# A change to a kernel

A Trainium2 kernel in raw Bass. Each change is traced through the code before it is run; then its result is given, and at the end why.

## The inputs

From the reference program:

~~~python
kernel_name = 'mk_conv_preact_d4_conv_nchw64_r2_cbf0e9'
~~~

The reference program's inputs, by name, type and shape:

~~~text
x: float32 [16, 32, 64, 64]
L0_conv_weight: float32 [32, 32, 6, 6]
L0_conv_bias: float32 [32]
L1_conv_offset_w: float32 [18, 32, 3, 3]
L1_conv_offset_b: float32 [18]
L1_conv_prelu_a: float32 [1]
L1_conv_dconv_w: float32 [32, 4, 3, 3]
L1_conv_dconv_b: float32 [32]
L2_conv_conv_w: float32 [4, 32, 32, 3, 3]
L2_conv_ds_w: float32 [32, 32, 1, 1]
L2_conv_bn_gamma: float32 [5, 32]
L2_conv_bn_beta: float32 [5, 32]
L2_conv_bn_mean: float32 [5, 32]
L2_conv_bn_var: float32 [5, 32]
L3_conv_W_conv: float32 [32, 32, 3, 3]
L3_conv_b_conv: float32 [32]
L3_conv_W_edge: float32 [32, 32]
L3_conv_W_att1: float32 [4, 32]
L3_conv_b_att1: float32 [4]
L3_conv_W_att2: float32 [32, 4]
L3_conv_b_att2: float32 [32]
~~~

## The kernel

This version passes the check below. Parts that the changes do not touch are left out, as marked.

~~~python
from contextlib import ExitStack
import concourse.bass as bass
from concourse import mybir
F32 = mybir.dt.float32
BF16 = mybir.dt.bfloat16
I32 = mybir.dt.int32
ALU = mybir.AluOpType
ACT = mybir.ActivationFunctionType
AX = mybir.AxisListType
N, C, H, W = 16, 32, 64, 64
STRIPS = 4
P = STRIPS * C
RS = H // STRIPS
PIX = RS * W
HALF = PIX // 2
PR, PW = RS + 2, W + 2
TAPS = 9
CORNERS = 4
FREQ = 6
TR, TC = RS // 4, W // 4
NT = TR * TC
SUB = PIX // 128
Q = STRIPS * SUB
OFFC = 2 * TAPS
PARTS = 8
JB = Q // PARTS
IDX = 4
# ... lines 28 to 38 stand in the diff
WQ = 4
WT = WIN // WQ
ROWS = 2 * PAIRS + WIN
# ... lines 42 to 48 left out
A_DVE = ["moments0", "spread0", "norm0", "freqs", "inverse", "x1", "moments1", "spread1", "norm1", "offsets_read",
         "index", "selectors", "weights", "hats"]
A_PE = (["mean0", "var0"] + [f"freq{a}" for a in range(FREQ)] + ["mean1", "var1", "offconva"]
        + [f"patch{j}" for j in PATCH_ORDER[0]] + ["offconvb"] + [f"patch{j}" for j in PATCH_ORDER[1]]
        + ["offsets", "coords"])
A_ACT = (["std0"] + [f"freq{a}" for a in range(FREQ)] + ["conv", "std1", "windows", "offconva"]
# ... lines 55 to 60 left out
         "std3", "edgea", "edgeb", "squeeze", "excite"]
V_BIAS0, V_BIASD, V_GAMMA, V_BETA, V_MEAN, V_VAR, V_BIAS3, V_ATT2 = 0, 1, 2, 7, 12, 17, 22, 23
NVEC = 24
# ... lines 64 to 72 stand in the diff
    return isinstance(n, int) and n == 0
class Events:
    def __init__(self, sem, names):
        self.sem, self.names = sem, names
    def at(self, n, name):
        return n * len(self.names) + self.names.index(name) + 1
class Chain:
    def __init__(self, eng, sem):
        self.eng, self.sem, self.n = eng, sem, 0
    def add(self, ins):
        self.n += 1
        ins.then_inc(self.sem, 1)
        return self.n
    def upto(self, n):
        self.eng.wait_ge(self.sem, n)
    def join(self):
        self.eng.wait_ge(self.sem, self.n)
    def step(self, ins):
        self.add(ins)
        self.join()
# ... lines 93 to 97 left out
def schedule(eng, chain, slot, prepare=None):
# ... lines 99 to 113 left out
def build(nc, x, w0, w1off, w1d, w2t, w2n, wds, w3t, w3e, watt1, watt2, vecs, off_bias, prelu_a, batt1, out):
    with ExitStack() as ctx:
        def sb(name, shape, dt=F32):
            return ctx.enter_context(nc.sbuf_tensor(name, shape, dt))
        def psum(name, shape):
            return ctx.enter_context(nc.psum_tensor(name, shape, F32))
# ... lines 120 to 129 stand in the diff
        one_col = sb("one_col", [P, 1])
        minus_row = sb("minus_row", [P, 1])
        group_mask = sb("group_mask", [P, 8])
        vec = sb("vec", [P, NVEC])
# ... lines 134 to 136 left out
        w_freq = sb("w_freq", [P, FREQ * FREQ, STRIPS, C])
        w_off = sb("w_off", [P, TAPS, STRIPS, OFFC])
        w_dconv = sb("w_dconv", [P, CHUNKS, 8, 4])
        w_dense = sb("w_dense", [P, DT, 8, 4])
# ... lines 141 to 151 left out
        x1_next = sb("x1_next", [P, PIX])
# ... lines 153 to 157 left out
        w_next = sb("w_next", [P, Q, GTAPS, CORNERS])
        idx_next = sb("idx_next", [P, Q * GTAPS], I32)
        bn_a = sb("bn_a", [P, 2, 6])
        mv_a = sb("mv_a", [P, 8])
        ring = [sb(f"ring{j}", [P, 2, gathers(j), PATCH]) for j in range(JB)]
        idx_part = sb("idx_part", [P, IDX, JB * GTAPS], I32)
        w_cur = sb("w_cur", [P, Q, GTAPS, CORNERS])
        row_in = [sb(f"row_in{b}", [P, PAIRS, HALF]) for b in range(2)]
        select = [sb(f"select{b}", [P, PAIRS, HALF]) for b in range(2)]
        col_hat = [sb(f"col_hat{b}", [P, WT, HALF]) for b in range(2)]
# ... lines 168 to 174 stand in the diff
        xn_c = sb("xn_c", [P, PR, PW])
        act_c = sb("act_c", [P, PR, PW], BF16)
# ... lines 177 to 181 left out
        pool_c = sb("pool_c", [P, 4])
        hidden = sb("hidden", [4, 1])
        attn = sb("attn", [P, 1])
        ps_a = psum("ps_a", [P, 2, HALF])
        ps_t = psum("ps_t", [P, HALF])
        ps_y = psum("ps_y", [P, HALF])
        ps_r = psum("ps_r", [P, 2, HALF])
        ps_c = psum("ps_c", [P, 2, HALF])
        w_freq_in = sem("w_freq_in")
        off_in = sem("off_in")
        vec_in = sem("vec_in")
# ... lines 193 to 202 left out
        a_dve, a_pe, a_act = Events(sem("a_dve"), A_DVE), Events(sem("a_pe"), A_PE), Events(sem("a_act"), A_ACT)
# ... lines 204 to 221 left out
        tile_weighed = sem("tile_weighed")
        dense_folded = sem("dense_folded")
# ... lines 224 to 231 stand in the diff
        c_flat = wino_c[:].rearrange("p r b c -> p (r b c)")
        t_flat = wino_t[:].rearrange("p a b -> p (a b)")
        v_flat = wino_v[:].rearrange("p a r b c -> p (a r b c)")
        wino_y = c_flat[:, 0:16 * NT].rearrange("p (w r t) -> p w r t", w=4, r=4)
        off_rows = c_flat[0:STRIPS * OFFC, 0:PIX]
        windows = v_flat[:, 0:2 * (PIX + W)].rearrange("p (d x) -> p d x", d=2)
        assert 8 * Q * TAPS == FREQ * FREQ * NT
        off_t, cell = (t_flat[:, i * 2 * Q * TAPS:(i + 1) * 2 * Q * TAPS].rearrange("p (d q k) -> p d q k", d=2, k=TAPS)
                       for i in range(2))
# ... lines 241 to 248 stand in the diff
        zeros = values[:, 0, 0, 0:4].rearrange("p k c -> p (k c)")
        inner_a = xn_a[:, 1:RS + 1, 1:W + 1]
        inner_c = xn_c[:, 1:RS + 1, 1:W + 1]
        inner_act = act_c[:, 1:RS + 1, 1:W + 1]
        def rows(t):
            return t.rearrange("p (r w) -> p r w", w=W)
        raw = work_c[:].rearrange("p s f -> p (s f)")
        raw0 = stage[:].rearrange("p q k c -> p (q k c)")[:, 0:FREQ * FREQ * C]
# ... lines 257 to 274 left out
        def _(sp):
# ... lines 276 to 285 left out
            def halo(t, done):
                sp.dma_start(t[C:P, 0, 1:W + 1], t[0:P - C, RS, 1:W + 1]).then_inc(done, 16)
                sp.dma_start(t[0:P - C, RS + 1, 1:W + 1], t[C:P, 1, 1:W + 1]).then_inc(done, 16)
# ... lines 289 to 306 left out
            def load_rows(n, s):
                g, e = divmod(s, DT)
                lo, cols = dense_tap(e) * (H * W) + g * HALF, dense_cols(e)
                part = coord_table[bass.ds((n % 2) * ROWS, ROWS), lo:lo + cols]
# ... lines 311 to 318 left out
            def load_cols(n, s):
                g, e = divmod(s, DT)
                lo, cols = dense_tap(e) * (H * W) + g * HALF, dense_cols(e)
                part = coord_table[bass.ds((n % 2) * ROWS, ROWS), lo:lo + cols]
# ... lines 323 to 339 left out
            def a(n, s):
                if s == 0 and not known_zero(n):
                    sp.wait_ge(a_dve.sem, a_dve.at(n - 1, "x1"))
                    load_x(n)
                if s == 3:
                    sp.wait_ge(a_dve.sem, a_dve.at(n, "norm0"))
                    halo(xn_a, halo_a)
                    if known_zero(n):
                        load_later()
                if s == 18:
                    sp.wait_ge(a_dve.sem, a_dve.at(n, "norm1"))
                    halo(xn_a, halo_a)
                if s in (20, 22):
                    r = (s - 20) // 2
                    sp.wait_ge(a_act.sem, a_act.at(n, f"patch{PATCH_ORDER[r][-1]}"))
                    sp.dma_start(table[bass.ds((n % 2) * (H * W), H * W), :].rearrange("(q r p) f -> r p q f", r=2, p=P)[r],
                                 stage[:].rearrange("p q k c -> p q (k c)")).then_inc(table_out, 16)
                if s == 28:
                    sp.wait_ge(a_dve.sem, a_dve.at(n, "hats"))
                    sp.dma_start(coord_table[bass.ds((n % 2) * ROWS, ROWS), :].rearrange("r (a p) -> a r p", p=P),
                                 coords_t).then_inc(coords_out, 16)
                    load_image(n)
            def c(n, s):
                if s == 4:
                    sp.wait_ge(c_dve.sem, c_dve.at(n, "norm2"))
                    halo(xn_c, halo_c)
                if s in (8, 11, 14):
                    sp.wait_ge(c_dve.sem, c_dve.at(n, f"relu{(s - 8) // 3}"))
                    halo(act_c, halo_c)
                if s == 21:
                    sp.wait_ge(c_dve.sem, c_dve.at(n, "norm3"))
                    halo(xn_c, halo_c)
                if s == 26:
                    sp.wait_ge(c_dve.sem, c_dve.at(n, "out"))
                    for k in range(STRIPS):
                        sp.dma_start(out[bass.ds(n, 1), :, k * RS:(k + 1) * RS, :].rearrange("n c r w -> (n c) (r w)"),
                                     y_out[k * C:(k + 1) * C, :]).then_inc(out_stored, 16)
            def slot(n, s):
                if live(n + (s + 1) // SLOTS):
# ... lines 379 to 388 stand in the diff
        @block.gpsimd
        def _(pool):
# ... lines 391 to 394 left out
            chain.step(nc.gpsimd.memset(same_channel[:], 0.0))
            nc.gpsimd.affine_select(out=ident[:], in_=zeros, compare_op=ALU.not_equal, fill=1.0, base=0,
                                    pattern=[[-1, P]], channel_multiplier=1).then_inc(idents_ready, 1)
            sc = same_channel[:].rearrange("p (s c) -> p s c", c=C)
            for s in range(STRIPS):
                chain.step(nc.gpsimd.affine_select(out=sc, in_=sc, compare_op=ALU.not_equal, fill=1.0 / STRIPS,
                                                   base=-s * C, pattern=[[0, STRIPS], [-1, C]], channel_multiplier=1))
            nc.gpsimd.memset(eps_col[:], EPS).then_inc(idents_ready, 1)
# ... lines 403 to 409 stand in the diff
                chain.step(nc.gpsimd.iota(minus_row[ps], pattern=[[0, 1]], base=0, channel_multiplier=-1,
                                          allow_small_or_imprecise_dtypes=True))
# ... lines 412 to 418 left out
            with pool.Fori(0, N) as n:
                with pool.Fori(0, PARTS // IDX) as quad:
                    pool.wait_ge(table_out, n * 32 + 32)
                    for h in range(IDX):
                        pool.wait_ge(idx_placed, n * PARTS + quad * IDX + (h + 1))
                        for j in range(JB):
                            pool.wait_ge(weighted, freed)
                            pool.reg_add(freed, freed, 1)
                            for k in range(gathers(j)):
# ... lines 428 to 431 left out
                                ).then_inc(gathered[(h % 2) * JB + j], 16)
        @block.scalar
        def _(act):
# ... lines 435 to 437 left out
            for s in range(STRIPS):
                ps = slice(s * C, (s + 1) * C)
                nc.scalar.copy(w_freq[ps, :, s, :], raw0[ps, :].rearrange("p (f o) -> p f o", o=C)).then_inc(prep_act, 1)
            act.wait_ge(idents_ready, 2)
            act.wait_ge(vec_in, 16 * (2 * STRIPS + 1))
            nc.scalar.activation(prep_small[:, 0:5], vec[:, V_VAR:V_VAR + 5], ACT.Sqrt, bias=eps_col[:]
                                 ).then_inc(prep_act, 1)
            def prepare_rest():
                act.wait_ge(prep_pe, 1)
                nc.scalar.copy(w_down[:], ps_c[:, 0, 0:P]).then_inc(prep_act, 1)
# ... lines 448 to 454 stand in the diff
                act.wait_ge(row_in_in[s % 2], (n * (SLOTS // 2) + s // 2 + 1) * 32)
                if not known_zero(n) or s >= 2:
                    act.wait_ge(rows_made, (u - 1) * WT)
                sel = select[s % 2][:, :, 0:cols]
                nc.scalar.activation(sel, row_in[s % 2][:, :, 0:cols], ACT.Abs, bias=minus_row[:]).then_inc(row_in_read, 1)
                act.wait_ge(row_in_read, u + 1)
                nc.scalar.activation(sel, sel, ACT.Relu, bias=one_col[:], scale=-1.0).then_inc(select_made, 1)
            def place_image(n):
                act.wait_ge(image_in, (n + 1) * (16 * 2 * PAIRS))
                if not known_zero(n):
                    act.wait_ge(rows_made, n * (SLOTS * WT))
                last = PAIRS * WIN * C - 2 * C
                nc.scalar.copy(image_flat[:, 0:last], image_next[:, 0:last]).then_inc(image_ready, 1)
                nc.scalar.copy(image_flat[0:H, last:], image_next[0:H, last:]).then_inc(image_ready, 1)
            def turn(n, g, k):
                part = n * PARTS + g
                act.wait_ge(turned, part * CHUNKS + (k + 1))
# ... lines 472 to 492 stand in the diff
                    nc.scalar.activation(mv_a[:, 4:5], ps_a[:, 0, 1:2], ACT.Sqrt, bias=eps_col[:]).then_inc(a_act.sem, 1)
                if s in (10, 11):
                    for f in range(3 * (s - 10), 3 * (s - 9)):
                        act.wait_ge(a_pe.sem, a_pe.at(n, f"freq{f}"))
                        nc.scalar.copy(wino_m[:, f, :], ps_a[:, f % 2, 0:FREQ * NT]).then_inc(a_act.sem, 1)
                if s == 16:
                    act.wait_ge(a_dve.sem, a_dve.at(n, "inverse"))
                    dst = x1_next[:].rearrange("p (t r c w) -> p w r t c", t=TR, r=4, c=TC, w=4)
                    src = wino_y.rearrange("p w r (t c) -> p w r t c", c=TC)
                    for y in range(4):
                        if y == 3:
                            chain.join()
                        ins = nc.scalar.activation(dst[:, y], src[:, y], ACT.Identity, bias=vec[:, V_BIAS0:V_BIAS0 + 1])
                        if y < 3:
                            chain.add(ins)
                    ins.then_inc(a_act.sem, 1)
                if s == 18:
                    act.wait_ge(a_pe.sem, a_pe.at(n, "var1"))
                    nc.scalar.activation(mv_a[:, 4:5], ps_a[:, 0, 1:2], ACT.Sqrt, bias=eps_col[:]).then_inc(a_act.sem, 1)
                if s == 19:
                    act.wait_ge(halo_a, n * 64 + 64)
                    act.wait_ge(a_dve.sem, a_dve.at(n, "norm1"))
# ... lines 515 to 524 left out
                if s == 25:
                    act.wait_ge(a_dve.sem, a_dve.at(n, "index"))
                    place(n, 0)
                    place(n, 1)
                if s == 26:
                    act.wait_ge(a_pe.sem, a_pe.at(n, "coords"))
                    nc.scalar.copy(turned_in.rearrange("p d s -> p (d s)"), ps_a[:, 0, 0:3 * P]).then_inc(a_act.sem, 1)
            def off_rows_of(n, h):
                act.wait_ge(a_pe.sem, a_pe.at(n, "offconv" + "ab"[h]))
                nc.scalar.activation(off_rows[:, h * HALF:(h + 1) * HALF], ps_a[0:STRIPS * OFFC, 0], ACT.Identity,
                                     bias=offb[:]).then_inc(a_act.sem, 1)
# ... lines 536 to 546 left out
            def affine_half(n, name, i, h):
                act.wait_ge(c_pe.sem, c_pe.at(n, name + "ab"[h]))
                nc.scalar.activation(t_c[:, h * HALF:(h + 1) * HALF] if i < 4 else t_d[:, h * HALF:(h + 1) * HALF],
                                     ps_c[:, h], ACT.Identity, bias=bn_bias[:, i:i + 1],
                                     scale=bn_scale[:, i:i + 1]).then_inc(c_act.sem, 1)
            def c(n, s):
                if s == 4:
                    act.wait_ge(c_pe.sem, c_pe.at(n, "var2"))
                    nc.scalar.activation(mv_c[:, 4:5], ps_c[:, 0, 1:2], ACT.Sqrt, bias=eps_col[:]).then_inc(c_act.sem, 1)
                if s in (5, 6):
                    if s == 5:
                        act.wait_ge(out_stored, (n + 1) * (16 * STRIPS))
                    affine_half(n, "conv0", 0, s - 5)
                if s == 7:
                    affine(n, "down", 4)
                if s in (9, 12, 15):
                    affine(n, f"conv{s // 3 - 2}", s // 3 - 2)
                if s == 21:
                    act.wait_ge(c_pe.sem, c_pe.at(n, "var3"))
                    nc.scalar.activation(mv_c[:, 4:5], ps_c[:, 0, 1:2], ACT.Sqrt, bias=eps_col[:]).then_inc(c_act.sem, 1)
                if s in (23, 24):
                    h = s - 23
                    act.wait_ge(c_pe.sem, c_pe.at(n, "edge" + "ab"[h]))
                    nc.scalar.activation(t_c[:, h * HALF:(h + 1) * HALF], ps_c[:, h], ACT.Identity, bias=bias3[:],
                                         accum_out=pool_c[:, h:h + 1]).then_inc(c_act.sem, 1)
                if s == 25:
                    act.wait_ge(c_pe.sem, c_pe.at(n, "squeeze"))
                    nc.scalar.activation(hidden[:], ps_c[0:4, 0, 0:1], ACT.Relu, bias=b_att1[:],
                                         scale=1.0 / (H * W)).then_inc(c_act.sem, 1)
                    act.wait_ge(c_pe.sem, c_pe.at(n, "excite"))
                    nc.scalar.activation(attn[:], ps_c[:, 1, 0:1], ACT.Sigmoid, bias=vec[:, V_ATT2:V_ATT2 + 1]
                                         ).then_inc(c_act.sem, 1)
            def slot(n, s):
                g, e = divmod(s, DT)
                before = (n, g - 1) if g > 0 else (n - 1, PARTS - 1)
                if s == 0 and live(n):
                    place_image(n)
                if live(n + (s + 1) // SLOTS):
                    make_select(n + (s + 1) // SLOTS, (s + 1) % SLOTS)
                if e == 0:
# ... lines 587 to 602 stand in the diff
            v = nc.vector
            chain = Chain(dve, dve_chain)
# ... lines 605 to 608 left out
            chain.join()
# ... lines 610 to 612 left out
            def prepare_rest():
# ... lines 614 to 643 left out
                for s in range(STRIPS):
                    ps = slice(s * C, (s + 1) * C)
# ... lines 646 to 656 left out
                for s in range(STRIPS):
                    ps = slice(s * C, (s + 1) * C)
# ... lines 659 to 687 left out
            stt = v.scalar_tensor_tensor
# ... lines 689 to 721 left out
            def a(n, s):
                cols = [xn_a[:, :, j:j + 4 * TC - 3:4] for j in range(FREQ)]
# ... lines 724 to 754 left out
                if s == 9:
                    chain.join()
                    sums(rws, temps(TR * FREQ * TC, FREQ * TC),
                               [wino_v[:, a_].rearrange("p r b c -> p r (b c)") for a_ in range(FREQ)]).then_inc(a_dve.sem, 1)
                if s == 12:
                    dve.wait_ge(a_act.sem, a_act.at(n, f"freq{FREQ - 1}"))
# ... lines 761 to 767 left out
                if s == 15:
                    chain.join()
                    inverse_tail(my, temps(4 * NT, NT), y).then_inc(a_dve.sem, 1)
                if s == 16:
                    dve.wait_ge(a_act.sem, a_act.at(n, "conv"))
                    v.tensor_tensor(x1_next[:], x1_next[:], x0[:], ALU.add).then_inc(a_dve.sem, 1)
                    dve.wait_ge(a_dve.sem, a_dve.at(n, "x1"))
                    moments(x1_next, bn_a, mv_a, a_dve.sem)
# ... lines 776 to 781 left out
                if s == 23:
                    dve.wait_ge(a_pe.sem, a_pe.at(n, "offsets"))
                    for h in range(2):
                        for d in range(2):
                            if h * 2 + d == 3:
                                chain.join()
                            src = ps_a[:, h, 0:4 * STRIPS * OFFC].rearrange("p (j s d k) -> p j s d k", j=4, s=STRIPS, d=2)
                            dst = off[:, d].rearrange("p (s j) k -> p j s k", j=SUB)[:, 4 * h:4 * h + 4]
                            ins = v.tensor_copy(dst, src[:, :, :, d, :])
                            if h * 2 + d < 3:
                                chain.add(ins)
                    ins.then_inc(a_dve.sem, 1)
                    dve.wait_ge(vec_in, 16 * (2 * STRIPS + 1))
                    dve.wait_ge(a_dve.sem, a_dve.at(n, "offsets_read"))
# ... lines 796 to 802 stand in the diff
                    chain.step(v.tensor_scalar(t_, o_, ROUND, ROUND, ALU.add, ALU.subtract))
                    chain.step(v.tensor_tensor(c_, t_, o_, ALU.is_gt))
                    chain.step(v.tensor_tensor(c_, t_, c_, ALU.subtract))
                    chain.step(v.tensor_scalar(c_, c_, 0.0, float(H - 1), ALU.max, ALU.min))
                    chain.step(stt(hat[:, 0, 0], cell[:, 0], float(W), cell[:, 1], ALU.mult, ALU.add))
                    if not known_zero(n):
                        dve.wait_ge(idx_placed, n * PARTS)
                    chain.step(v.tensor_scalar(idx_next[:].rearrange("p (q k) -> p q k", k=GTAPS),
                                               hat[:, 0, 0, :, 0:GTAPS], base_row[:], None, ALU.add))
# ... lines 812 to 824 stand in the diff
                    lo = hat[:, 0].rearrange("p d q k -> p (d q k)")
                    hi = hat[:, 1].rearrange("p d q k -> p (d q k)")
                    chain.add(v.tensor_scalar(hi, t_, 0.0, None, ALU.max))
                    chain.step(v.tensor_scalar(lo, t_, -1.0, 1.0, ALU.mult, ALU.add))
                    chain.step(stt(lo, t_, 1.0, lo, ALU.add, ALU.min))
                    for i in range(CORNERS):
                        if i == CORNERS - 1:
                            chain.join()
                        ins = v.tensor_tensor(w_next[:, :, :, i], hat[:, i // 2, 0, :, 0:GTAPS],
# ... lines 834 to 836 left out
                    ins.then_inc(a_dve.sem, 1)
# ... lines 838 to 846 left out
                if s == 28:
# ... lines 848 to 853 left out
                    v.tensor_scalar(coords_t[:, 2 * PAIRS:], coords_t[:, 2 * PAIRS:], 1.0, 1.0, ALU.min, ALU.subtract
                                    ).then_inc(a_dve.sem, 1)
            def add_conv(n):
                dve.wait_ge(conv_saved, (n + 1) * PARTS)
                v.tensor_tensor(x2[:], conv_out[:], x1_cur[:], ALU.add).then_inc(x2_ready, 1)
            def weigh_tile(n, s, t):
                tile, cols = (n * SLOTS + s) * WT + t, dense_cols(s % DT)
                if t == 0:
                    dve.wait_ge(col_hat_in[s % 2], (n * (SLOTS // 2) + s // 2 + 1) * (16 * WQ))
                dve.wait_ge(rows_made, tile + 1)
                hat_t = col_hat[s % 2][:, t, 0:cols]
                v.tensor_tensor(hat_t, ps_r[:, (s + t) % 2, 0:cols], hat_t, ALU.mult).then_inc(tile_weighed, 1)
            def gathered_tile(g, j):
                return ring[j][:, g % 2]
            def weigh_corners(n, g, j):
# ... lines 869 to 875 stand in the diff
                tile = gathered_tile(g, j)
                return chain.add(v.tensor_tensor(tile[:, :, 0:2 * C], tile[:, :, 0:2 * C], tile[:, :, 2 * C:], ALU.add))
            def add_columns(n, g, j):
                part, tile = n * PARTS + g, gathered_tile(g, j)
                if not known_zero(n) or g >= 2:
                    dve.wait_ge(turned, (part - 1) * CHUNKS)
                v.tensor_tensor(values[:, g % 2, j, 0:gathers(j), :], tile[:, :, 0:C], tile[:, :, C:2 * C], ALU.add
# ... lines 883 to 889 stand in the diff
                        dve.wait_ge(weighted, m * Q + RING)
                    chain.step(v.tensor_copy(w_cur[:], w_next[:]))
                if live(n):
                    weigh_tile(n, s, 0)
                if live(m):
                    k = weigh_corners(m, g, j)
                if live(n):
                    weigh_tile(n, s, 1)
                if live(m):
                    chain.upto(k)
                    k = add_rows(g, j)
                if live(n):
                    weigh_tile(n, s, 2)
# ... lines 903 to 908 stand in the diff
                chain.add(v.tensor_scalar(t, t, M, M, ALU.add, ALU.subtract))
            def to_relu(dst, state, tmp):
                chain.step(v.tensor_scalar(tmp, state, HT_SCALE / RELU_SCALE, M, ALU.mult, ALU.add))
                return v.tensor_scalar(dst, rows(tmp), M, None, ALU.subtract)
            def c(n, s):
                tc_, td_, dn, st = t_c, t_d, int_down, int_state
                if s == 2:
                    add_conv(n)
                    dve.wait_ge(x2_ready, n + 1)
# ... lines 918 to 982 left out
                if s == 22:
                    dve.wait_ge(halo_c, n * 160 + 160)
                    dve.wait_ge(c_dve.sem, c_dve.at(n, "norm3"))
                    chain.step(v.tensor_tensor(rows(td_), xn_c[:, 0:RS, 1:W + 1], xn_c[:, 2:RS + 2, 1:W + 1],
                                               ALU.subtract))
                    stt(td_, td_, -1.0, td_, ALU.mult, ALU.max).then_inc(c_dve.sem, 1)
                if s == 26:
                    dve.wait_ge(c_act.sem, c_act.at(n, "excite"))
# ... lines 991 to 1006 stand in the diff
            dve.wait_ge(idents_ready, 2)
            dve.wait_ge(grid_ready, 1)
# ... lines 1009 to 1011 left out
        def _(pe):
            mm = nc.tensor.matmul
# ... lines 1014 to 1019 left out
            def mean(e_dve, e_pe, n, which, mv, ps):
                pe.wait_ge(e_dve.sem, e_dve.at(n, "moments" + which))
                mm(ps[:, 0, 0:1], same_channel[:], mv[:, 0:1], start=True, stop=True).then_inc(e_pe.sem, 1)
            def var(e_dve, e_pe, n, which, mv, ps):
                pe.wait_ge(e_dve.sem, e_dve.at(n, "spread" + which))
                mm(ps[:, 0, 1:2], same_channel[:], mv[:, 3:4], start=True, stop=True).then_inc(e_pe.sem, 1)
            def flat_w(w, k):
                return w[:, k].rearrange("p s c -> p (s c)")
            def a_stats(n, s):
                if s == 2:
                    if not known_zero(n):
                        pe.wait_ge(a_act.sem, a_act.at(n - 1, "coords"))
                    mean(a_dve, a_pe, n, "0", mv_a, ps_a)
                if s == 3:
                    var(a_dve, a_pe, n, "0", mv_a, ps_a)
                if s == 17:
                    mean(a_dve, a_pe, n, "1", mv_a, ps_a)
                if s == 18:
                    var(a_dve, a_pe, n, "1", mv_a, ps_a)
            def a_convs(n, s):
                if s in (10, 11):
                    if s == 10:
                        pe.wait_ge(a_dve.sem, a_dve.at(n, "freqs"))
                    for f in range(3 * (s - 10), 3 * (s - 9)):
                        if f >= 2:
                            pe.wait_ge(a_act.sem, a_act.at(n, f"freq{f - 2}"))
                        for b_ in range(FREQ):
                            ins = mm(ps_a[:, f % 2, b_ * NT:(b_ + 1) * NT], flat_w(w_freq, f * FREQ + b_),
                                     wino_v[:, f, :, b_, :], start=True, stop=True)
                        ins.then_inc(a_pe.sem, 1)
                if s == 19:
                    pe.wait_ge(halo_a, n * 64 + 64)
                    pe.wait_ge(a_dve.sem, a_dve.at(n, "norm1"))
                    off_conv(n, 0)
                if s == 20:
                    pe.wait_ge(a_act.sem, a_act.at(n, "windows"))
                    patches(n, 0)
                if s == 21:
                    pe.wait_ge(a_act.sem, a_act.at(n, f"patch{PATCH_ORDER[0][2]}"))
                    off_conv(n, 1)
                if s == 22:
                    patches(n, 1)
                if s == 23:
                    pe.wait_ge(a_act.sem, a_act.at(n, f"patch{PATCH_ORDER[1][-1]}"))
                    for j in range(SUB):
                        ins = nc.tensor.transpose(ps_a[:, j // 4, (j % 4) * STRIPS * OFFC:(j % 4 + 1) * STRIPS * OFFC],
                                                  off_rows[:, j * P:(j + 1) * P], ident[0:STRIPS * OFFC, 0:STRIPS * OFFC])
                    ins.then_inc(a_pe.sem, 1)
                if s == 26:
                    pe.wait_ge(a_dve.sem, a_dve.at(n, "selectors"))
                    for d in range(3):
                        ins = nc.tensor.transpose(ps_a[:, 0, d * P:(d + 1) * P],
                                                  sel_next[:, d].rearrange("p i q -> p (i q)"), ident[:])
                    ins.then_inc(a_pe.sem, 1)
            def off_conv(n, h):
                for k in range(TAPS):
                    r0, dx = h * (RS // 2) + k // 3, k % 3
                    ins = mm(ps_a[0:STRIPS * OFFC, 0], w_off[:, k].rearrange("p s o -> p (s o)"),
                             xn_a[:, r0:r0 + RS // 2, dx:dx + W], start=(k == 0), stop=(k == TAPS - 1))
                ins.then_inc(a_pe.sem, 1)
            def patches(n, r):
                for i, j in enumerate(PATCH_ORDER[r]):
# ... lines 1082 to 1087 left out
                    for k in range(CORNERS):
                        dy, dx = k // 2, k % 2
                        p0 = j * P + dy * W
                        ins = nc.tensor.transpose(ps_a[:, (i + r) % 2, k * P:(k + 1) * P], windows[:, dx, p0:p0 + P],
                                                  ident[:])
                    ins.then_inc(a_pe.sem, 1)
            def row_tile(n, s, t):
                tile, cols = (n * SLOTS + s) * WT + t, dense_cols(s % DT)
                if t == 0:
                    if s == 0:
                        pe.wait_ge(image_ready, n * 2 + 2)
                    pe.wait_ge(select_made, n * SLOTS + s + 1)
                if not known_zero(n) or s > 0 or t == 2:
                    pe.wait_ge(tile_weighed, tile - 1)
                for m in range(PAIRS):
                    ins = mm(ps_r[:, (s + t) % 2, 0:cols], image[:, m, t], select[s % 2][:, m, 0:cols], start=(m == 0),
                             stop=(m == PAIRS - 1))
# ... lines 1105 to 1123 stand in the diff
                    ins = nc.tensor.transpose(ps_t[:, j * P:(j + 1) * P],
                                              values[:, g % 2, j, 4 * k:4 * k + 4].rearrange("p k c -> p (k c)"), ident[:])
# ... lines 1126 to 1139 stand in the diff
                    r0 = h * (RS // 2) + dy
                    ins = mm(ps_c[:, h], flat_w(w, k0 + k), t[:, r0:r0 + RS // 2, dx:dx + W], start=(k == 0),
                             stop=(k == TAPS - 1 and extra is None))
                if extra is not None:
                    ins = mm(ps_c[:, h], w_edge[:].rearrange("p s c -> p (s c)"), extra[:, h * HALF:(h + 1) * HALF],
                             start=False, stop=True)
                ins.then_inc(c_pe.sem, 1)
            def c_stats(n, s):
                if s == 3:
                    mean(c_dve, c_pe, n, "2", mv_c, ps_c)
                if s == 4:
                    var(c_dve, c_pe, n, "2", mv_c, ps_c)
                if s == 20:
                    mean(c_dve, c_pe, n, "3", mv_c, ps_c)
                if s == 21:
                    var(c_dve, c_pe, n, "3", mv_c, ps_c)
            def c_convs(n, s):
                if s == 5:
                    pe.wait_ge(c_dve.sem, c_dve.at(n, "norm2"))
                    pe.wait_ge(halo_c, n * 160 + 32)
                if s in (5, 6):
                    conv(n, "conv0", xn_c, w_sign0, 0, s - 5)
                if s == 7:
                    for h in range(2):
                        pe.wait_ge(c_act.sem, c_act.at(n, "conv0" + "ab"[h]))
                        mm(ps_c[:, h], w_down[:], xn_c[:, 1 + h * (RS // 2):1 + (h + 1) * (RS // 2), 1:W + 1], start=True,
                           stop=True).then_inc(c_pe.sem, 1)
                if s in (9, 12, 15):
                    i = s // 3 - 2
                    pe.wait_ge(c_act.sem, c_act.at(n, "downb" if i == 1 else f"conv{i - 1}b"))
                    pe.wait_ge(c_dve.sem, c_dve.at(n, f"relu{i - 1}"))
                    pe.wait_ge(halo_c, n * 160 + 32 * (i + 1))
                    for h in range(2):
                        conv(n, f"conv{i}", act_c, w_signs, (i - 1) * TAPS, h)
                if s == 23:
                    pe.wait_ge(c_dve.sem, c_dve.at(n, "edges"))
                if s in (23, 24):
                    conv(n, "edge", xn_c, w_edge_conv, 0, s - 23, t_d)
                if s == 25:
                    pe.wait_ge(c_act.sem, c_act.at(n, "edgeb"))
                    mm(ps_c[0:4, 0, 0:1], w_att1[:], pool_c[:, 0:1], start=True, stop=False)
                    mm(ps_c[0:4, 0, 0:1], w_att1[:], pool_c[:, 1:2], start=False, stop=True).then_inc(c_pe.sem, 1)
                    pe.wait_ge(c_act.sem, c_act.at(n, "squeeze"))
# ... lines 1183 to 1195 stand in the diff
                        if e == DT - 1 and t == 0:
# ... lines 1197 to 1206 stand in the diff
                        for k in range(CHUNKS):
                            fold(n, g, k)
# ... lines 1209 to 1246 left out
~~~

## The check

Each version is built for the chip and then run in the instruction-level simulator with its race detector on. The run must end, and the outputs must be finite and agree with the reference within bounds. A version can fail by a data race, a semaphore race, a deadlock, NaN or inf, wrong values, a read of memory that it has not written, or a refusal by the build. The simulator fills memory that was never written with NaN and refuses most reads of bytes that still belong to an earlier tile.

## Change 1, to the kernel above

~~~diff
--- before.py
+++ after.py
@@ -28,11 +28,13 @@
 RING = 2 * JB
 PATCH = CORNERS * C
 CONVS = 4
-DT = 4
+DT = 3
 EXTRA = 2
 GTAPS = TAPS - DT + 1
 CHUNKS = (GTAPS + 3) // 4
 SLOTS = PARTS * DT
+STEPS = 32
+SELT = 4
 GW = 11
 WIN = GW + 1
 PAIRS = 3
@@ -64,9 +66,15 @@
 def gathers(j):
     return GTAPS - (j < EXTRA)
 def dense_tap(e):
-    return DT - 1 - e
+    return SELT - 1 - e
+def dense_blocks(e):
+    return EXTRA if e == DT - 1 else JB
 def dense_cols(e):
-    return (EXTRA if e == DT - 1 else JB) * 128
+    return dense_blocks(e) * 128
+def block_at(g, j):
+    return j * PARTS + g
+def steps(s):
+    return range(s * STEPS // SLOTS, (s + 1) * STEPS // SLOTS)
 def live(n):
     return not isinstance(n, int) or 0 <= n < N
 def known_zero(n):
@@ -120,10 +128,10 @@
         def sem(name):
             return ctx.enter_context(nc.semaphore(name))
         table = nc.dram_tensor("patch_table", [2 * H * W, PATCH], F32).ap()
-        coord_table = nc.dram_tensor("coord_table", [1 + 2 * ROWS, DT * H * W], F32).ap()[1:, :]
+        coord_table = nc.dram_tensor("coord_table", [1 + 2 * ROWS, SELT * H * W], F32).ap()[1:, :]
         ident = sb("ident", [P, P])
         same_channel = sb("same_channel", [P, P])
-        grid_y = sb("grid_y", [P, Q, TAPS])
+        grid_y = sb("grid_y", [P, Q, 3])
         grid_x = sb("grid_x", [P, TAPS])
         base_row = sb("base_row", [P, 1])
         eps_col = sb("eps_col", [P, 1])
@@ -168,7 +176,6 @@
         image = sb("image", [P, PAIRS, WT, P])
         values = sb("values", [P, 2, JB, 4 * CHUNKS, C])
         samples = sb("samples", [P, CHUNKS, HALF])
-        y_parts = sb("y_parts", [P, HALF])
         conv_out = sb("conv_out", [P, PIX])
         x1_cur = sb("x1_cur", [P, PIX])
         x2 = sb("x2", [P, PIX])
@@ -224,8 +231,6 @@
         turned = sem("turned")
         copied = sem("copied")
         folded = sem("folded")
-        y_copied = sem("y_copied")
-        y_summed = sem("y_summed")
         conv_saved = sem("conv_saved")
         x2_ready = sem("x2_ready")
         wino_m = wino_v[:].rearrange("p a r b c -> p a (r b c)")
@@ -241,8 +246,8 @@
         hat = t_flat[:, 4 * Q * TAPS:].rearrange("p (u d q k) -> p u d q k", u=2, d=2, k=TAPS)
         off = c_flat[:, 0:2 * Q * TAPS].rearrange("p (d q k) -> p d q k", d=2, k=TAPS)
         turned_in = c_flat[:, 576:576 + 3 * P].rearrange("p (d s) -> p d s", d=3)
-        sel_next = c_flat[:, 960:960 + 3 * DT * Q].rearrange("p (d i q) -> p d i q", d=3, i=DT)
-        assert DT * Q == P and ROWS * P == FREQ * TR * FREQ * TC
+        sel_next = c_flat[:, 960:960 + 3 * SELT * Q].rearrange("p (d i q) -> p d i q", d=3, i=SELT)
+        assert SELT * Q == P and ROWS * P == FREQ * TR * FREQ * TC
         coords_t = v_flat.rearrange("p (r s) -> p r s", s=P)
         image_next = t_flat[:, 0:PAIRS * WIN * C]
         image_flat = image[:].rearrange("p m t f -> p (m t f)")
@@ -379,10 +384,11 @@
                     load_cols(n + (s + 1) // SLOTS, (s + 1) % SLOTS)
                 if live(n + (s + 2) // SLOTS):
                     load_rows(n + (s + 2) // SLOTS, (s + 2) % SLOTS)
-                if live(n + 1):
-                    a(n + 1, s)
-                if live(n - 1):
-                    c(n - 1, s)
+                for x_ in steps(s):
+                    if live(n + 1):
+                        a(n + 1, x_)
+                    if live(n - 1):
+                        c(n - 1, x_)
             sp.wait_ge(zeroed, 5)
             schedule(sp, Chain(sp, None), slot)
             sp.wait_ge(out_stored, 16 * STRIPS * (N + 1))
@@ -403,7 +409,7 @@
             pool.wait_ge(idents_ready, 2)
             for half in range(2):
                 ps = slice(half * W, half * W + W)
-                chain.step(nc.gpsimd.iota(grid_y[ps], pattern=[[2, Q], [1, 3], [0, 3]], base=half - 1,
+                chain.step(nc.gpsimd.iota(grid_y[ps], pattern=[[2, Q], [1, 3]], base=half - 1,
                                           channel_multiplier=0, allow_small_or_imprecise_dtypes=True))
                 chain.step(nc.gpsimd.iota(grid_x[ps], pattern=[[0, 3], [1, 3]], base=-1,
                                           channel_multiplier=1, allow_small_or_imprecise_dtypes=True))
@@ -448,7 +454,8 @@
             def place(n, g):
                 if not known_zero(n) or g >= IDX:
                     act.wait_ge(weighted, (n * PARTS + g - 3) * JB + RING)
-                nc.scalar.copy(idx_part[:, g % IDX, :], idx_next[:, g * (JB * GTAPS):(g + 1) * (JB * GTAPS)]
+                nc.scalar.copy(idx_part[:, g % IDX, :].rearrange("p (j k) -> p j k", k=GTAPS),
+                               idx_next[:].rearrange("p (j g k) -> p g j k", g=PARTS, k=GTAPS)[:, g]
                                ).then_inc(idx_placed, 1)
             def make_select(n, s):
                 u, cols = n * SLOTS + s, dense_cols(s % DT)
@@ -472,21 +479,13 @@
                 if not known_zero(n) or g > 0:
                     act.wait_ge(folded, (part - 1) * CHUNKS + (k + 1))
                 nc.scalar.copy(samples[:, k, :], ps_t[:]).then_inc(copied, 1)
-            def copy_y(n, g):
-                part = n * PARTS + g
-                act.wait_ge(folded, (part + 1) * CHUNKS)
-                act.wait_ge(dense_folded, (part + 1) * (DT * WT))
-                if not known_zero(n) or g > 0:
-                    act.wait_ge(y_summed, part)
-                nc.scalar.copy(y_parts[:], ps_y[:]).then_inc(y_copied, 1)
             def save_conv(n, g):
                 part = n * PARTS + g
                 if g == 0 and not known_zero(n):
                     act.wait_ge(x2_ready, n)
-                act.wait_ge(y_summed, part + 1)
-                strip = slice((g // 2) * C, (g // 2 + 1) * C)
-                nc.scalar.activation(conv_out[strip, (g % 2) * HALF:(g % 2 + 1) * HALF], ps_t[strip, :], ACT.Identity,
-                                     bias=vec[strip, V_BIASD:V_BIASD + 1], scale=float(STRIPS)).then_inc(conv_saved, 1)
+                act.wait_ge(folded, (part + 1) * CHUNKS)
+                nc.scalar.activation(conv_out[:, g * P:(g + 1) * P], ps_y[:, (g % 2) * P:(g % 2 + 1) * P], ACT.Identity,
+                                     bias=vec[:, V_BIASD:V_BIASD + 1]).then_inc(conv_saved, 1)
             def a(n, s):
                 if s == 3:
                     act.wait_ge(a_pe.sem, a_pe.at(n, "var0"))
@@ -587,16 +586,15 @@
                     if live(n) and g < PARTS - 2:
                         place(n, g + 2)
                     if live(before[0]):
-                        copy_y(*before)
-                if e == 1 and live(before[0]):
-                    save_conv(*before)
-                if e == 3 and live(n):
+                        save_conv(*before)
+                if e == DT - 1 and live(n):
                     for k in range(CHUNKS):
                         turn(n, g, k)
-                if live(n + 1):
-                    a(n + 1, s)
-                if live(n - 1):
-                    c(n - 1, s)
+                for x_ in steps(s):
+                    if live(n + 1):
+                        a(n + 1, x_)
+                    if live(n - 1):
+                        c(n - 1, x_)
             schedule(act, chain, slot, prepare_rest)
         @block.vector
         def _(dve):
@@ -796,7 +794,8 @@
                     chain.step(v.tensor_scalar(t_, o_, 0.0, slope[:], ALU.min, ALU.mult))
                     chain.step(stt(o_, o_, 0.0, t_, ALU.max, ALU.add))
                 if s == 24:
-                    chain.add(v.tensor_tensor(off[:, 0], grid_y[:], off[:, 0], ALU.add))
+                    rows_y = off[:, 0].rearrange("p q (y x) -> p q y x", y=3)
+                    chain.add(v.tensor_tensor(rows_y, grid_y[:][:, :, :, None].to_broadcast([P, Q, 3, 3]), rows_y, ALU.add))
                     chain.step(v.tensor_tensor(off[:, 1], grid_x[:][:, None, :].to_broadcast([P, Q, TAPS]), off[:, 1],
                                                ALU.add))
                     chain.step(v.tensor_scalar(o_, o_, -1.0, float(H), ALU.max, ALU.min))
@@ -812,13 +811,21 @@
                     v.tensor_scalar(base_row[:], base_row[:], -1.0, float(H * W), ALU.mult, ALU.add
                                     ).then_inc(a_dve.sem, 1)
                 if s == 25:
-                    first = TAPS - DT
-                    chain.add(v.tensor_copy(sel_next[:, 0], off[:, 0].rearrange("p q k -> p k q")[:, first:TAPS]))
-                    chain.step(v.tensor_scalar(sel_next[:, 2], cell[:, 1].rearrange("p q k -> p k q")[:, first:TAPS],
-                                               1.0 / GW, -0.5 + 0.5 / GW, ALU.mult, ALU.add))
+                    by_part = lambda t: t.rearrange("p (j g) k -> p k g j", g=PARTS)[:, TAPS - SELT:TAPS]
+                    to = [sel_next[:, d].rearrange("p i (g j) -> p i g j", j=JB) for d in range(3)]
+                    for i in range(SELT):
+                        chain.add(v.tensor_copy(to[0][:, i], by_part(off[:, 0])[:, i]))
+                        chain.add(v.tensor_scalar(to[2][:, i], by_part(cell[:, 1])[:, i], 1.0 / GW, -0.5 + 0.5 / GW, ALU.mult,
+                                                  ALU.add))
+                    chain.join()
                     chain.step(v.tensor_scalar(sel_next[:, 2], sel_next[:, 2], ROUND, ROUND, ALU.add, ALU.subtract))
-                    stt(sel_next[:, 1], sel_next[:, 2], -float(GW), off[:, 1].rearrange("p q k -> p k q")[:, first:TAPS],
-                        ALU.mult, ALU.add).then_inc(a_dve.sem, 1)
+                    for i in range(SELT):
+                        if i == SELT - 1:
+                            chain.join()
+                        ins = stt(to[1][:, i], to[2][:, i], -float(GW), by_part(off[:, 1])[:, i], ALU.mult, ALU.add)
+                        if i < SELT - 1:
+                            chain.add(ins)
+                    ins.then_inc(a_dve.sem, 1)
                 if s == 26:
                     dve.wait_ge(a_dve.sem, a_dve.at(n, "selectors"))
                     chain.step(v.tensor_tensor(t_, o_, c_, ALU.subtract))
@@ -869,7 +876,7 @@
                 taps = gathers(j)
                 dve.wait_ge(gathered[(g % 2) * JB + j], n * (16 * taps * (PARTS // 2)) + (g // 2 + 1) * 16 * taps)
                 tile = gathered_tile(g, j).rearrange("p k (m c) -> p (k m) c", c=C)
-                wts = w_cur[:, g * JB + j, 0:taps].rearrange("p k m -> p (k m)")[:, :, None].to_broadcast(
+                wts = w_cur[:, block_at(g, j), 0:taps].rearrange("p k m -> p (k m)")[:, :, None].to_broadcast(
                     [P, taps * CORNERS, C])
                 return chain.add(v.tensor_tensor(tile, tile, wts, ALU.mult))
             def add_rows(g, j):
@@ -883,7 +890,7 @@
                                 ).then_inc(weighted, 1)
             def b(n, s):
                 g, e = divmod(s, DT)
-                m, g, j = (n, g, e + 1) if e < JB - 1 else (n, g + 1, 0) if g < PARTS - 1 else (n + 1, 0, 0)
+                m, g, j = (n, g, e + 2) if e < DT - 1 else (n, g + 1, 0) if g < PARTS - 1 else (n + 1, 0, 0)
                 if s == SLOTS - 1 and live(m):
                     dve.wait_ge(a_dve.sem, a_dve.at(m, "weights"))
                     if live(n):
@@ -903,6 +910,10 @@
                 if live(m):
                     chain.upto(k)
                     add_columns(m, g, j)
+                if live(m) and e == DT - 1:
+                    chain.upto(weigh_corners(m, g, 1))
+                    chain.upto(add_rows(g, 1))
+                    add_columns(m, g, 1)
             M = ROUND
             def to_int(t):
                 chain.step(v.tensor_scalar(t, t, 127.0, -127.0, ALU.min, ALU.max))
@@ -991,16 +1002,15 @@
                     stt(y_out, tc_, attn[:], x3, ALU.mult, ALU.add).then_inc(c_dve.sem, 1)
             def slot(n, s):
                 b(n, s)
-                if live(n + 1):
-                    a(n + 1, s)
-                if live(n - 1):
-                    c(n - 1, s)
-                if s == 3 and live(n):
-                    if not known_zero(n):
-                        dve.wait_ge(x2_ready, n)
-                    chain.add(v.tensor_copy(x1_cur[:], x1_next[:]))
+                for x_ in steps(s):
                     if live(n + 1):
-                        chain.join()
+                        a(n + 1, x_)
+                    if live(n - 1):
+                        c(n - 1, x_)
+                    if x_ == 3 and live(n):
+                        if not known_zero(n):
+                            dve.wait_ge(x2_ready, n)
+                        chain.step(v.tensor_copy(x1_cur[:], x1_next[:]))
             dve.wait_ge(off_in, 16 * STRIPS)
             diagonal(w_off, raw_off.rearrange("p (k o) -> p k o", o=OFFC))
             chain.join()
@@ -1105,19 +1115,21 @@
                 ins.then_inc(rows_made, 1)
             def fold_dense(n, s):
                 g, e = divmod(s, DT)
-                part, cols = n * PARTS + g, dense_cols(e)
-                if e == 0 and (not known_zero(n) or g > 0):
-                    pe.wait_ge(y_copied, part)
+                if e == 0 and (not known_zero(n) or g >= 2):
+                    pe.wait_ge(conv_saved, n * PARTS + g - 1)
                 for t in range(WT):
                     pe.wait_ge(tile_weighed, (n * SLOTS + s) * WT + t + 1)
-                    mm(ps_y[(t + 1) * C:(t + 2) * C, 0:cols], w_dense[:, dense_tap(e)].rearrange("p g o -> p (g o)"),
-                       col_hat[s % 2][:, t, 0:cols], start=(e == 0), stop=(e == DT - 1)).then_inc(dense_folded, 1)
+                    for j in range(dense_blocks(e)):
+                        ins = mm(ps_y[j * C:(j + 1) * C, (g % 2) * P:(g % 2 + 1) * P],
+                                 w_dense[:, DT - 1 - e].rearrange("p g o -> p (g o)"),
+                                 col_hat[s % 2][:, t, j * P:(j + 1) * P], start=(e == 0 and t == 0), stop=False)
+                    ins.then_inc(dense_folded, 1)
             def turn(n, g, k):
                 part = n * PARTS + g
                 if k == 0:
                     pe.wait_ge(weighted, part * JB + (RING + JB))
                     if not known_zero(n) or g > 0:
-                        pe.wait_ge(conv_saved, part)
+                        pe.wait_ge(copied, part * CHUNKS)
                 else:
                     pe.wait_ge(copied, part * CHUNKS + k)
                 for j in range(JB):
@@ -1126,14 +1138,11 @@
                 ins.then_inc(turned, 1)
             def fold(n, g, k):
                 pe.wait_ge(copied, (n * PARTS + g) * CHUNKS + (k + 1))
-                mm(ps_y[0:C, :], w_dconv[:, k].rearrange("p g o -> p (g o)"), samples[:, k, :], start=(k == 0),
-                   stop=(k == CHUNKS - 1)).then_inc(folded, 1)
-            def sum_y(n, g):
-                part = n * PARTS + g
-                pe.wait_ge(y_copied, part + 1)
-                pe.wait_ge(copied, (part + 1) * CHUNKS)
-                mm(ps_t[(g // 2) * C:(g // 2 + 1) * C, :], same_channel[:, 0:C], y_parts[:], start=True, stop=True
-                   ).then_inc(y_summed, 1)
+                for j in range(JB):
+                    ins = mm(ps_y[j * C:(j + 1) * C, (g % 2) * P:(g % 2 + 1) * P],
+                             w_dconv[:, k].rearrange("p g o -> p (g o)"), samples[:, k, j * P:(j + 1) * P], start=False,
+                             stop=(k == CHUNKS - 1))
+                ins.then_inc(folded, 1)
             def conv(n, name, t, w, k0, h, extra=None):
                 for k in range(TAPS):
                     dy, dx = k // 3, k % 3
@@ -1183,13 +1192,6 @@
                     mm(ps_c[:, 1, 0:1], w_att2[:], hidden[:], start=True, stop=True).then_inc(c_pe.sem, 1)
             def slot(n, s):
                 g, e = divmod(s, DT)
-                before = (n, g - 1) if g > 0 else (n - 1, PARTS - 1)
-                if live(n + 1):
-                    a_stats(n + 1, s)
-                if live(n - 1):
-                    c_stats(n - 1, s)
-                if e == 1 and live(before[0]):
-                    sum_y(*before)
                 if live(n):
                     for t in range(WT):
                         row_tile(n, s, t)
@@ -1197,10 +1199,15 @@
                             turn(n, g, 0)
                     if e == DT - 1:
                         turn(n, g, 1)
-                if live(n + 1):
-                    a_convs(n + 1, s)
-                if live(n - 1):
-                    c_convs(n - 1, s)
+                for x_ in steps(s):
+                    if live(n + 1):
+                        a_stats(n + 1, x_)
+                    if live(n - 1):
+                        c_stats(n - 1, x_)
+                    if live(n + 1):
+                        a_convs(n + 1, x_)
+                    if live(n - 1):
+                        c_convs(n - 1, x_)
                 if live(n):
                     fold_dense(n, s)
                     if e == DT - 1:
~~~

### Trace

1. Hunks in order.
- Constants: `DT` 4→3, so `GTAPS` 7, `CHUNKS` 2, `SLOTS` 24; new `STEPS` 32, `SELT` 4.
- Helpers `dense_tap`, `dense_blocks`, `block_at`, `steps`.
- `coord_table` width uses `SELT`; `grid_y` is [P,32,3].
- `y_parts`, `y_copied`, `y_summed` removed.
- `sel_next` and its assert use `SELT`.
- SP: `a`, `c` run over `steps(s)`.
- Pool: shorter `grid_y` iota.
- `place` reads `idx_next` as (j g k).
- `copy_y` removed; `save_conv` reads `ps_y` and waits on `folded`.
- ACT slot: `save_conv` at e==0, `turn` at e==2.
- DVE: `grid_y` broadcast; `sel_next` in (g j) order; `w_cur` by `block_at`; block order in `b`; an extra j=1 block; the `x1_cur` copy at step 3.
- PE: `fold_dense` and `fold` accumulate into `ps_y[j*C.., (g%2)*P..]`; `turn` waits on `copied`; `sum_y` removed; the stats move after the row tiles.

2. Shapes and space. P=128, HALF=512, Q=32, JB=4, WT=3, ROWS=18. The assert gives 4·32=128 and 18·128=2304=6·4·6·16. `sel_next` spans 960..1344 as before. Growth per partition: `ring` +4·2·512=4096 B, `w_next` and `w_cur` +1024, the index tiles +192; `grid_y` −768, `y_parts` −2048, `w_dense` −128. The net is +2368 B. Several allocations are left out, so the total cannot be formed.

3. Steps per slot. steps(0)={0}, steps(2)={2,3}, steps(3)={4}, steps(19)={25}, steps(20)={26,27}, steps(21)={28}, steps(23)={30,31}. All 32 steps run once, in order. `coord_table` is stored at slot 21, and `load_rows(n+1,0)` comes at slot 22. "weights" is signalled in the step-26 block (slot 20), before the `w_cur` copy in slot 23.

4. Taps. Are all nine covered? `gathers` is 6,6,7,7. `dense_tap(e)` is 3,2,1, that is taps 8,7,6 of `TAPS - SELT:TAPS`. Tap 6 is dense only for j<2 (`dense_blocks(2)`=2) and gathered for j≥2. Each block therefore has nine taps. The loads of `w_dense`, `w_dconv` and the zeroing of `values` are left out.

5. Pixel layout. Block q = j·8+g is strip j, pixels g·128.. of that strip. `place`, `w_cur[:, block_at(g, j)]` and `by_part` all split q as (j g). In `sel_next` the column is i·32+g·4+j, so `lo = dense_tap(e)*4096 + g*HALF` picks the four blocks of part g. The output quadrant j goes to `conv_out[j*C.., g*P:(g+1)*P]`. The old scale of 4 undid the 1/4 in `same_channel`, and both are gone. The indices agree. The `grid_y` iota writes all 96 values of both partition halves before the broadcast read.

6. Block order on DVE. Slot (−1,23) does (0,0,0) and (0,0,1); slot 0 does j=2, slot 1 j=3, slot 2 (g=1, j=0 and 1). `weighted` rises in pool's j order, four per part. PE `turn(0,0,0)` in slot 2 waits for 0+8+4=12, reached after slot 1 given the `RING` offset that the constants imply. `add_columns` for part 1 has no `turned` wait; part 2 waits for 2, produced in slot 2. The extra block uses `chain.upto` between its three operations, which closes its same-engine dependencies.

7. Accumulation flags. At e=0, t=0 each j starts its own quadrant (partitions 0, 32, 64, 96, the legal column positions). The Trainium skill, "PSUM — Partial Sum Buffer", states that a first matmul clears bits, not data, over bank × quadrant. Part g's group ends with `fold` before part g+1's first matmul in PE order, so only finished data loses its bits. The sums hold.

8. Removed waits. `copy_y` waited on `dense_folded`; `save_conv` waits only on `folded >= (part+1)*2`. The Trainium skill, "TensorE: Matmul & The Clock Gate", states that matmuls end in program order, so the last `fold` implies the dense matmuls. `ps_t` lost the writer `sum_y`; `turn` k=0 waits `copied >= part*2`, which covers both earlier ACT reads. `conv_out` against `add_conv` keeps `act.wait_ge(x2_ready, n)`.

9. `ps_y` between ACT and PE. `ps_y` is [128, 512] fp32, 2 KiB per partition, one bank's size. The two halves in use are columns 0..127 and 128..255, bytes 0..1023, so both lie in the same bank.
Reader: `save_conv(0,0)` in ACT slot 3 reads `ps_y[:, 0:128]` on all four quadrants after `folded >= 2`.
Writer: `fold_dense(0,3)` (g=1, e=0) writes `ps_y[j*C.., 128:256]` on all four quadrants. Its guard is `if e == 0 and (not known_zero(n) or g >= 2)`. With a literal n=0 there is no wait. With a register n it waits `conv_saved >= n*8+1-1`, which leaves out the save of part 8n.
Middle trip, g=4: the wait is `conv_saved >= 3`, the saves of parts 0..2. The save of part 3, in the same slot 12 on ACT, is not included. Last trip, n=15, g=7: the wait is 126, parts up to 125, while part 126 is being read. The wait protects the same columns two parts back, never the bank. The old wait `y_copied >= part` did cover the previous part's read.

10. Does another chain order them? In PE slot 3, `row_tile` waits `select_made >= 4`, made in ACT slot 2, before `save_conv`. It also waits on `tile_weighed`, which DVE raises after `rows_made` and `col_hat_in`; `load_cols` for slot 3 is issued in SP slot 2. Step 4 has no printed PE work for image 1, and `c(-1)` is not live. `fold_dense` then needs only `tile_weighed`. The next PE wait on later ACT work is `select_made >= 6` in slot 5: `make_select(0,4)` precedes `save_conv` in ACT slot 3, so slot 4's fold is uncovered as well. In the other direction ACT waits for nothing that PE does after `fold(0,0,1)`, except `rows_made >= 9` in `make_select(0,4)`, which slot 2 already gave. The Trainium skill, "PSUM — Partial Sum Buffer", states that a TensorE write and a ScalarE read in one bank × quadrant collide even on disjoint columns and must be guarded by bank. The ACT read and the PE writes are unordered, for every part.

11. Moved stats and deadlock. PE now runs row tiles and both turns before the stats. Those need DVE's `b` and ACT's `turn`, both placed ahead of the `a`/`c` steps on their engines; ACT `turn` waits on `folded` of the previous part. `add_conv` (step 2, slot 2) waits `conv_saved >= 8n`, given in ACT slot 0. `place(n,0)` in slot 19 waits for parts up to 8n−4, weighed by slot 13 of the previous image. The `x1_cur` copy follows `x2_ready` and joins. No cycle shows in the printed lines; several DVE steps are left out.

12. Weighing. Indices, flags and counts close. The SBUF growth of 2368 B could be refused at build, but no printed total supports that. The missing order on the `ps_y` bank is structural, present on every schedule, and first met at image 0, slot 3, when `save_conv(0,0)` reads while `fold_dense(0,3)` may write. The bytes are disjoint, so a pass is possible only if the detector ignores banks. The forecast is a PSUM bank conflict reported as a data race.

Verdict before the run: it fails with a data race (chance of passing: 14 in 100).

### Result

The version failed with a data race.

~~~text
PsumBankConflict: PSUM bank conflict (core 0): PE WRITE(ps_y) and the earlier Activation READ(ps_y) both use PSUM bank 3, partitions 0-31, and nothing orders them: the earlier instruction is Activation instruction #51 and engine PE is only synchronized with Activation instructions through #47.
Prior Instruction I-2150 : ACT Activation wait:S[folded]>=2 out=[dt.float32@conv_out_set:[[1024, 128], [1, 128]]] in=[dt.float32@ps_y_set:[[512, 128], [1, 128]], dt.float32@vec_set+1:[[24, 128], [1, 1]], 1, 0] func=ActivationFunctionType.Identity  update:S[conv_saved]++1
Current Instruction I-6216 :  PE Matmult wait:S[tile_weighed]>=10 out=[dt.float32@ps_y_set+128:[[512, 32], [1, 128]]] in=[dt.float32@col_hat1_set:[[1536, 128], [1, 128]], dt.float32@w_dense_set+64:[[96, 128], [1, 32]]] start_tensor_calc=True stop_tensor_calc=False tile_size=(128, 32) tile_position=(0, 0) 
~~~

## Trying a fix

Step 9 found this fault. The prior instruction, `folded`>=2 with `conv_saved`++, is `save_conv(0, 0)`; the current one, `tile_weighed`>=10 into `ps_y`+128, is `fold_dense(0, 3)`. PE must wait for all previous saves, `conv_saved` >= `n * PARTS + g`. The five `psum` tensors already fill eight banks.

~~~diff
--- before.py
+++ after.py
@@ -1116,6 +1116,6 @@
             def fold_dense(n, s):
                 g, e = divmod(s, DT)
-                if e == 0 and (not known_zero(n) or g >= 2):
-                    pe.wait_ge(conv_saved, n * PARTS + g - 1)
+                if e == 0 and (not known_zero(n) or g > 0):
+                    pe.wait_ge(conv_saved, n * PARTS + g)
                 for t in range(WT):
                     pe.wait_ge(tile_weighed, (n * SLOTS + s) * WT + t + 1)
~~~

The first matmul of every part now follows the save of the part before, and that save already follows its last fold, so the bank alternates between PE and ACT. The new risk is a cycle: ACT reaches `save_conv` in the same slot after `make_select` and `place`, whose printed waits are met by work of earlier slots, and `x2_ready` comes from slot 2. A second fault in left-out lines, or the SBUF total, remains possible. Chance of passing: 77 in 100.

The patched version passed the check.

The run confirms that the wait on the immediately preceding save clears the conflict, and that no cycle or second fault shows; the SBUF total fits. The patched version was not run on a chip. The patch cures the fault: `g > 0` skips only part 0 of image 0, which has no earlier save. It gives up the overlap of a part's save with the next part's dense fold, so the two column halves under `g % 2` no longer serve one.

## Why change 1 failed

The rule that decides the case is the one that step 10 cites from the Trainium skill's PSUM page: two engines on one bank × quadrant collide even on disjoint columns, so the guard goes by bank. On a chip an overlap raises `PSUM_COLLISION` and can give the reader wrong data (not run).

In the original kernel `pe.wait_ge(y_copied, part)` held PE until ScalarE had read the previous part.

The trace in hindsight. Steps 9 and 10 decided it: they named the pair in the message, the skipped or too low `conv_saved` wait, and the absence of another ordering chain.

Step 11 holds in "`place(n,0)` in slot 19 waits for parts up to 8n−4, weighed by slot 13": the wait (8n−3)·4+8 less the offset 8 covers 8n−3 parts, so part 8n−4 is g=4 of image n−1, whose last block j=3 is weighed in slot 3·4+1=13. The closing words of step 10, "for every part", go beyond the printed lines: in slot 15 PE runs `patches` (step 20) before `fold_dense`, and the waits in `patches` are partly left out.

Steps 4, 6 (the `RING` offset) and 11 rested on left-out lines; the pass of the patched version bears out their outcome. The first message already settled the space doubt, since the build had accepted the kernel, and showed that the detector tracks banks.

To carry over. When a change double-buffers a PSUM tensor by column halves, compute its bytes per partition against the 2 KiB bank. If both halves share a bank and quadrant, the matmul must be ordered, by its own wait or by a chain of other waits, after the other engine's read of the immediately preceding part, not only after the read of the part two back.
